# Patch embedding, block-masked attention and a capacity-limited mixture-of-experts layer

A Trainium2 kernel in raw Bass, and a series of changes to it. Each change is traced through the code, then its result is given.

The kernel embeds 16 images as 592 tokens in five token tiles, runs 16-head attention over six groups of up to three images, and sends the tokens through eight experts with 93 slots each. PE does every matrix product and transpose into eight named PSUM banks. The scalar and vector engines empty those banks, while gpsimd computes low-order remainders, normalises attention weights and adds the output bias. The query and key projections form 32 units: 16 run before attention, and the other 16 are spread over the first six attention steps through bank 7. SBUF regions are reused by hand at fixed offsets, and every cross-engine order comes from explicit semaphore counts.

## The inputs

The reference program's inputs, by name, type and shape:

~~~text
x: float32 [16, 3, 96, 96]
L0_tok_W: float32 [256, 768]
L0_tok_b: float32 [256]
L0_tok_class_token: float32 [1, 1, 256]
L0_tok_pos_embedding: float32 [1, 37, 256]
L0_attn_Wq: float32 [256, 1024]
L0_attn_bq: float32 [1024]
L0_attn_Wk: float32 [256, 1024]
L0_attn_bk: float32 [1024]
L0_attn_Wv: float32 [256, 1024]
L0_attn_bv: float32 [1024]
L0_attn_Wo: float32 [1024, 256]
L0_attn_bo: float32 [256]
L0_ffn_router_w: float32 [256, 8]
L0_ffn_router_b: float32 [8]
L0_ffn_w1: float32 [8, 256, 1024]
L0_ffn_b1: float32 [8, 1024]
L0_ffn_w2: float32 [8, 1024, 256]
L0_ffn_b2: float32 [8, 256]
~~~

## The kernel

This version passes the check below. Parts that the changes do not touch are left out, as marked.

~~~python
from contextlib import ExitStack
import concourse.bass as bass
from concourse import mybir
IMAGES, CHANNELS, SIDE, PATCH = 16, 3, 96, 16
GRID = SIDE // PATCH
SEQ = GRID * GRID + 1
TOKENS = IMAGES * SEQ
D = 256
DC = D // 128
PATCH_IN = CHANNELS * PATCH * PATCH
PC = PATCH_IN // 128
HEADS, HD = 16, 64
PAIRS = HEADS * HD // 128
EXPERTS, HIDDEN = 8, 1024
HC = HIDDEN // 128
CAP = -(-TOKENS * 5 // (EXPERTS * 4))
SLOTS = EXPERTS * CAP
HALF_SLOTS = SLOTS // 2
EMB_ROWS = SEQ + 2
TILES = [(s, min(128, TOKENS - s)) for s in range(0, TOKENS, 128)]
NT = len(TILES)
PER = 3
AT = [(s, min(PER * SEQ, TOKENS - s)) for s in range(0, TOKENS, PER * SEQ)]
W3 = PER * SEQ
HALF = TOKENS // 2
EPS = 1e-5
BIG = 2.0 ** 126
C_ID, C_TRI, C_ONE, C_SLOT, C_EXP, C_ML, C_MR, C_EPS, C_END = 0, 128, 256, 384, 480, 488, 600, 712, 720
def build(nc, patches, wT, emb, emb_sel, consts, wq, wk, wv, bqk, bv, wo, bo, rw, rb, w1, b1, w2, b2, out):
    f32, f32r, bf16, u32 = mybir.dt.float32, mybir.dt.float32r, mybir.dt.bfloat16, mybir.dt.uint32
    ALU, ACT, AX = mybir.AluOpType, mybir.ActivationFunctionType, mybir.AxisListType
    ctx = ExitStack()
    with ctx:
        def sem(name):
            return ctx.enter_context(nc.semaphore(name))
        arena = ctx.enter_context(nc.sbuf_tensor("arena", [128, 212736 // 4], f32))
        base = nc.sbuf_base - 212736
        at = [base]
        def region(n_bytes):
            start = at[0]
            at[0] += -(-n_bytes // 32) * 32
            assert at[0] <= base + 212736
            return start
        def sb(name, shape, dt, offset=None):
            n_bytes = 2 if dt == bf16 else 4
            for n in shape[1:]:
                n_bytes *= n
            return nc.alloc_sbuf_tensor_at(name, shape, dt, offset=region(n_bytes) if offset is None else offset)
        EXPERT_BYTES = 4 * (DC * HIDDEN + HC * D)
        r_own = [region(EXPERT_BYTES), region(EXPERT_BYTES)]
        r_qkvw = region(4 * 3 * DC * 1024)
        r_patch = region(4 * (NT * PC * 128 + PC * D))
        r_v = region(4 * len(AT) * 1024)
        r_qk = region(4 * 2 * PAIRS * TOKENS)
        r_e = region(4 * 4 * 8 * W3)
        r_lnT = region(4 * DC * TOKENS)
        r_ot = region(4 * PAIRS * TOKENS)
        w_raw = sb("w_raw", [128, 3, DC, 1024], f32, r_own[0])
        w_hi = sb("w_hi", [128, 3, DC, 1024], f32r, r_qkvw)
        wqk_lo = [sb(f"wqk_lo{o}", [128, 2, DC, 512], f32r, r_ot + o * 4 * PAIRS // 2 * TOKENS) for o in range(2)]
        wv_lo = sb("wv_lo", [128, DC, 1024], f32r, r_e)
        lnT_hi = sb("lnT_hi", [128, DC, TOKENS], f32r, r_lnT)
        lnT_lo = sb("lnT_lo", [128, DC, TOKENS], f32r, r_own[0] + 4 * 3 * DC * 1024)
        b2_sb = sb("b2_sb", [CAP, EXPERTS, D], f32, r_qkvw + EXPERT_BYTES)
        patches_sb = sb("patches_sb", [128, NT, PC, 128], f32, r_patch)
        wT_sb = sb("wT_sb", [128, PC, D], f32, r_patch + 4 * NT * PC * 128)
        v_sb = sb("v_sb", [W3, len(AT), 1024], f32, r_v)
        hidden_sb = sb("hidden_sb", [128, 2, HC, CAP], f32, r_v + EXPERT_BYTES)
        qT_sb = sb("qT_sb", [128, PAIRS, TOKENS], f32, r_qk)
        kT_sb = sb("kT_sb", [128, PAIRS, TOKENS], f32, r_qk + 4 * PAIRS * TOKENS)
        p_sb = sb("p_sb", [128, NT, EXPERTS, CAP], f32r, r_qk)
        pT_sb = sb("pT_sb", [CAP, EXPERTS, TOKENS], f32r, r_qk + 4 * PAIRS * TOKENS)
        e_sb = sb("e_sb", [W3, 2, 2, 4, W3], f32, r_e)
        eT_sb = sb("eT_sb", [W3, 2, 2, 4, W3], f32, r_e + 4 * 16 * W3)
        x_hi = sb("x_hi", [128, NT, D], f32r, r_e)
        x_lo = sb("x_lo", [128, NT, D], f32r, r_e + 4 * NT * D)
        oT_sb = sb("oT_sb", [128, PAIRS, TOKENS], f32, r_ot)
        xe_sb = sb("xe_sb", [128, DC, EXPERTS, CAP], f32, r_ot)
        y_at = r_ot + 4 * DC * SLOTS
        y_sb = sb("y_sb", [CAP, 2, D], f32, y_at)
        y_hi = sb("y_hi", [CAP, 2, D], f32r, y_at + 4 * 2 * D)
        y_lo = sb("y_lo", [CAP, 2, D], f32r, y_at + 4 * 4 * D)
        slot_at = [r_own[0], r_patch, r_v, r_own[1], r_qkvw, r_own[0], r_patch, r_v]
        w1_sb = [sb(f"w1_{e}", [128, DC, HIDDEN], f32, slot_at[e]) for e in range(EXPERTS)]
        w2_sb = [sb(f"w2_{e}", [128, HC, D], f32, slot_at[e] + 4 * DC * HIDDEN) for e in range(EXPERTS)]
        wo_sb = sb("wo_sb", [128, PAIRS, D], f32)
        ones_bf = sb("ones_bf", [128, 128], bf16)
        upto_bf = sb("upto_bf", [128, 128], bf16)
        bv_sb = sb("bv_sb", [W3, 1024], f32)
        bo_sb = sb("bo_sb", [128, D], f32)
        h_sb = sb("h_sb", [128, NT, D], f32)
        ln_sb = sb("ln_sb", [128, 3, D], f32)
        lnT_sb = sb("lnT_sb", [128, DC, TOKENS], f32, r_lnT)
        const_sb = sb("const_sb", [128, C_END], f32)
        maskL = sb("maskL", [128, W3], bf16)
        maskR = sb("maskR", [128, 4, W3], bf16)
        emb_sb = sb("emb_sb", [EMB_ROWS, D], f32)
        sel_sb = sb("sel_sb", [EMB_ROWS, TOKENS], f32)
        bqk_sb = sb("bqk_sb", [128, 2, PAIRS], f32)
        rw_sb = sb("rw_sb", [128, DC, EXPERTS], f32)
        rb_sb = sb("rb_sb", [1, EXPERTS], f32)
        b1_sb = sb("b1_sb", [128, EXPERTS, HC], f32)
# ... lines 103 to 125 left out
        bank = [ctx.enter_context(nc.psum_tensor(f"bank{i}", [128, 512], f32)) for i in range(8)]
# ... lines 127 to 130 left out
        eps = const_sb[:, C_EPS:C_EPS + 1]
        def sems(names):
            return [sem(n) for n in names.split()]
        const_in, emb_in, bv_in, bqk_in, wo_in, bo_in, router_in, b1_in, b2_in = sems(
# ... lines 135 to 143 left out
            "patch_mm ln_T v_mm qk_mm scores_mm e_T pv_mm wo_mm router_mm count_mm dispatch_mm gate_mm "
            "gate_T p_T up_mm down_mm combine_mm y_final")
        (h_ready, std_ready, lnT_hi_ready, lnT_ready, qk0_ready, exp_ready, oT_ready, pT_ready, gate_exp_ready,
         xe0_ready, gate_rows_ready, gelu_ready) = sems(
            "h_ready std_ready lnT_hi_ready lnT_ready qk0_ready exp_ready oT_ready pT_ready gate_exp_ready "
            "xe0_ready gate_rows_ready gelu_ready")
        (bf_ready, stats_ready, mv_ready, rstd_ready, ln_ready, lnT_lo_ready, w_hi_ready, v_ready, qk1_ready,
         max_ready, inv_ready, eT_ready, h2_ready, top_ready, top_at_ready, first_ready, chosen_ready, logits_ready,
         slot_ready, p_ready, shifted_ready, gate_sum_ready, gate_inv_ready, gates_ready, gate_hi_ready,
         gate_lo_ready, xe1_ready, slot_gate_hi_ready, slot_gate_ready, y_biased, y_hi_ready, y_ready, out_ready) = sems(
            "bf_ready stats_ready mv_ready rstd_ready ln_ready lnT_lo_ready w_hi_ready v_ready qk1_ready "
            "max_ready inv_ready eT_ready h2_ready top_ready top_at_ready first_ready chosen_ready logits_ready "
            "slot_ready p_ready shifted_ready gate_sum_ready gate_inv_ready gates_ready gate_hi_ready "
            "gate_lo_ready xe1_ready slot_gate_hi_ready slot_gate_ready y_biased y_hi_ready y_ready out_ready")
        zero_ready, w_lo_ready, hb_ready, norm_ready, x_hi_ready, x_lo_ready, upto_ready = sems(
            "zero_ready w_lo_ready hb_ready norm_ready x_hi_ready x_lo_ready upto_ready")
        V_BANKS, QK_BANKS, LATE_QK_BANK = [0, 1, 2], [3, 4, 7], 7
        EMBED_BANKS = range(NT)
        E_BANKS, OUT_BANK = [4, 5], 6
        WO_BANKS = [7, 7, 0, 7, 3]
        ROUTER_BANKS = [1, 2, 0, 3, 4]
        LOGIT_COLS, COUNT_COLS = slice(0, EXPERTS), slice(EXPERTS, 2 * EXPERTS)
        XE_BANKS = [[0, 1], [2, 7]]
        P_BANK, GATE_BANKS, GATE_T_BANK = 6, [3, 4], 3
        UP_BANKS, DOWN_BANKS = [7, 4], [5, 6]
        def lnT_bank(i):
            return bank[5 + i % 2 if i < NT else 5]
        def score_bank(g, b):
            return bank[2 * (g % 2) + b]
        GROUPS = [(o, a) for o in range(2) for a in range(len(AT))]
        NG = len(GROUPS)
        QK_UNITS = [(pair, which, half) for pair in range(PAIRS) for which in range(2) for half in range(2)]
        EARLY = len(QK_UNITS) // 2
        LATE_AT = [list(range(EARLY + 3 * s, min(EARLY + 3 * s + 3, len(QK_UNITS)))) for s in range(len(AT))]
        WO_AT = {NG - 2 + t: t for t in range(NT - 1)}
        W_PIECES = [(i, c, half) for i in (2, 0, 1) for c in range(DC) for half in range(2)]
        V_PIECES = 4
        def late_unit(step, k):
            units = LATE_AT[step] if step < len(LATE_AT) else []
            return units[k] if k < len(units) else None
        block = ctx.enter_context(nc.Block())
        @block.sync
        def _(sp):
            for i in range(2):
                cs = slice(i * PC // 2, (i + 1) * PC // 2)
                sp.dma_start(patches_sb[:, 0, cs, :], patches[:, 0, cs, :]).then_inc(patch0_in[i], 16)
            for t in range(1, NT):
                sp.dma_start(patches_sb[:, t, :, :], patches[:, t, :, :]).then_inc(patches_in[t], 16)
            for i, w in ((2, wv), (0, wq), (1, wk)):
                sp.dma_start(w_raw[:, i, :, :], w.rearrange("(c p) n -> p c n", p=128)).then_inc(w_in[i], 16)
            sp.dma_start(wo_sb[:, :, :], wo.rearrange("(c p) n -> p c n", p=128)).then_inc(wo_in, 16)
            def load_expert(e):
                sp.dma_start(w1_sb[e][:, :, :], w1[e].rearrange("(c p) n -> p c n", p=128)).then_inc(expert_in[e], 16)
                sp.dma_start(w2_sb[e][:, :, :], w2[e].rearrange("(c p) n -> p c n", p=128)).then_inc(expert_in[e], 16)
            sp.wait_ge(patch_mm, NT)
            load_expert(1)
            sp.wait_ge(w_lo_ready, len(W_PIECES))
            load_expert(0)
            sp.wait_ge(v_mm, 2 * len(AT))
            sp.wait_ge(qk_mm, len(QK_UNITS))
            load_expert(3)
            load_expert(4)
            sp.dma_start(b2_sb[:, :, :], b2.unsqueeze(0).to_broadcast([CAP, EXPERTS, D])).then_inc(b2_in, 16)
            sp.wait_ge(pv_mm, NG)
            load_expert(2)
            for e, used in ((5, 0), (6, 1), (7, 2)):
                sp.wait_ge(down_mm, used + 1)
                load_expert(e)
            for t, (s, n) in enumerate(TILES):
                sp.wait_ge(out_ready, t + 1)
                sp.dma_start(out[s:s + n, :], h_sb[0:n, t, :]).then_inc(out_sent, 16)
            sp.wait_ge(out_sent, 16 * NT)
        @block.gpsimd
        def _(pool):
            pool.dma_start(bv_sb[:, :], bv.unsqueeze(0).to_broadcast([W3, 1024])).then_inc(bv_in, 16)
            pool.dma_start(bqk_sb[:, :, :], bqk).then_inc(bqk_in, 16)
            pool.dma_start(bo_sb[:, :], bo.unsqueeze(0).to_broadcast([128, D])).then_inc(bo_in, 16)
            pool.dma_start(rw_sb[:, :, :], rw.rearrange("(c p) n -> p c n", p=128)).then_inc(router_in, 16)
            pool.dma_start(rb_sb[:, :], rb.unsqueeze(0)).then_inc(router_in, 16)
            pool.dma_start(b1_sb[:, :, :], b1).then_inc(b1_in, 16)
            pool.memset(logits[:, :, :], 0.0).then_inc(zero_ready, 1)
            pool.memset(top8[:, :, :], 0.0).then_inc(zero_ready, 1)
            for k, (i, c, half) in enumerate(W_PIECES):
                cols = slice(half * 512, (half + 1) * 512)
                pool.wait_ge(w_hi_ready, k + 1)
                lo = wv_lo[:, c, cols] if i == 2 else wqk_lo[half][:, i, c, :]
                pool.tensor_tensor(lo, w_raw[:, i, c, cols], w_hi[:, i, c, cols].bitcast(f32), ALU.subtract)\
                    .then_inc(w_lo_ready, 1)
            pool.wait_ge(bo_in, 16)
            for t, (s, n) in enumerate(TILES):
                pool.wait_ge(ln_ready, t + 1)
                pool.tensor_tensor(h_sb[0:n, t, :], h_sb[0:n, t, :], bo_sb[0:n, :], ALU.add).then_inc(hb_ready, 1)
            for g, (o, a) in enumerate(GROUPS):
                n = AT[a][1]
                for b in range(2):
                    pool.wait_ge(inv_ready, 2 * g + b + 1)
                    e = e_sb[0:n, g % 2, b, :, 0:n]
                    pool.tensor_tensor(e, e, row_inv[0:n, g % 2, b, :].unsqueeze(2).to_broadcast([n, 4, n]),
                                       ALU.mult).then_inc(norm_ready, 1)
            def split_x(t):
                n = TILES[t][1]
                x = ln_sb[0:n, (NT + t) % 3, :]
                pool.wait_ge(ln_ready, NT + t + 1)
                pool.tensor_copy(x_hi[0:n, t, :], x).then_inc(x_hi_ready, 1)
                pool.wait_ge(x_hi_ready, t + 1)
                pool.tensor_tensor(x_lo[0:n, t, :], x, x_hi[0:n, t, :].bitcast(f32), ALU.subtract).then_inc(x_lo_ready, 1)
            def sum_chosen(t):
                n = TILES[t][1]
                pool.wait_ge(chosen_ready, t + 1)
                if t == 0:
                    pool.tensor_copy(chosen_upto[:, 0, :], chosen[:, 0, :]).then_inc(upto_ready, 1)
                else:
                    pool.wait_ge(upto_ready, t)
                    pool.tensor_tensor(chosen_upto[:, t, :], chosen_upto[:, t - 1, :], chosen[:, t, :],
                                       ALU.add).then_inc(upto_ready, 1)
            pool.wait_ge(e_T, 2 * NG)
            pool.wait_ge(pv_mm, NG)
            split_x(0)
            split_x(1)
            split_x(2)
            sum_chosen(0)
            split_x(3)
            sum_chosen(1)
            split_x(4)
            sum_chosen(2)
            sum_chosen(3)
        @block.scalar
        def _(act):
            for i in range(2):
                cs = slice(i * PC // 2, (i + 1) * PC // 2)
                act.dma_start(wT_sb[:, cs, :], wT[:, cs, :]).then_inc(wT_in[i], 16)
            act.dma_start(emb_sb[:, :], emb).then_inc(emb_in, 16)
            act.dma_start(sel_sb[:, :], emb_sel).then_inc(emb_in, 16)
            act.dma_start(const_sb[:, :], consts).then_inc(const_in, 16)
            def std_of(i):
                n = TILES[i % NT][1]
                act.wait_ge(mv_ready, i + 1)
                act.activation(std[0:n, i:i + 1], mean_var[0:n, i, 1:2], ACT.Sqrt, bias=eps[0:n, :]).then_inc(std_ready, 1)
            def copy_lnT(i):
                s, n = TILES[i % NT]
                act.wait_ge(ln_T, i + 1)
                src = lnT_bank(i)[:, 0:D].rearrange("p (c n) -> p c n", c=DC)[:, :, 0:n]
                if i < NT:
                    act.activation(lnT_hi[:, :, s:s + n], src, ACT.Copy).then_inc(lnT_hi_ready, 1)
                else:
                    act.activation(lnT_sb[:, :, s:s + n], src, ACT.Copy).then_inc(lnT_ready, 1)
            act.wait_ge(const_in, 16)
            for t, (s, n) in enumerate(TILES):
# ... lines 292 to 304 left out
            def exps(g):
                n = AT[GROUPS[g][1]][1]
                if g >= 2:
                    act.wait_ge(e_T, 2 * (g - 1))
                for b in range(2):
                    act.wait_ge(max_ready, 2 * g + b + 1)
                    for j in range(4):
                        act.activation(e_sb[0:n, g % 2, b, j, 0:n], score_bank(g, b)[0:n, j * W3:j * W3 + n], ACT.Exp,
                                       bias=neg_max[0:n, g % 2, b, j:j + 1],
                                       accum_out=row_sum[0:n, g % 2, b, j:j + 1]).then_inc(exp_ready, 1)
            def copy_oT(g):
                o, a = GROUPS[g]
                s, n = AT[a]
                act.wait_ge(pv_mm, g + 1)
                act.activation(oT_sb[:, 4 * o:4 * o + 4, s:s + n],
                               bank[OUT_BANK][:, 0:4 * W3].rearrange("p (j n) -> p j n", j=4)[:, :, 0:n],
                               ACT.Copy).then_inc(oT_ready, 1)
# ... lines 322 to 336 left out
            def copy_pT(t, q):
                s, n = TILES[t]
                act.wait_ge(p_T, 2 * t + q + 1)
                act.activation(pT_sb[:, 4 * q:4 * q + 4, s:s + n],
                               bank[P_BANK][0:CAP, :].rearrange("p (e n) -> p e n", e=4)[:, :, 0:n],
                               ACT.Copy).then_inc(pT_ready, 1)
# ... lines 343 to 372 left out
        def _(dve):
            def moments(i):
                t = i % NT
                n = TILES[t][1]
                dve.bn_stats(stats[0:n, i, :], h_sb[0:n, t, :]).then_inc(stats_ready, 1)
                dve.wait_ge(stats_ready, i + 1)
                dve.bn_aggr(mean_var[0:n, i, :], stats[0:n, i, :]).then_inc(mv_ready, 1)
            def normalise(i):
                t = i % NT
                n = TILES[t][1]
                dve.wait_ge(std_ready, i + 1)
                dve.reciprocal(rstd[0:n, i:i + 1], std[0:n, i:i + 1]).then_inc(rstd_ready, 1)
                dve.wait_ge(rstd_ready, i + 1)
                if i >= 3:
                    dve.wait_ge(ln_T, i - 2)
                if i >= NT + 3:
                    dve.wait_ge(x_lo_ready, i - NT - 2)
                dve.tensor_scalar(ln_sb[0:n, i % 3, :], h_sb[0:n, t, :], mean_var[0:n, i, 0:1],
                                  rstd[0:n, i:i + 1], ALU.subtract, ALU.mult).then_inc(ln_ready, 1)
            def lnT_low(t):
                s, n = TILES[t]
                dve.wait_ge(lnT_hi_ready, t + 1)
                dve.tensor_tensor(lnT_lo[:, :, s:s + n],
                                  lnT_bank(t)[:, 0:D].rearrange("p (c n) -> p c n", c=DC)[:, :, 0:n],
                                  lnT_hi[:, :, s:s + n].bitcast(f32), ALU.subtract).then_inc(lnT_lo_ready, 1)
            def weight_high(k):
                i, c, half = W_PIECES[k]
                cols = slice(half * 512, (half + 1) * 512)
                dve.wait_ge(w_in[i], 16)
                dve.tensor_copy(w_hi[:, i, c, cols], w_raw[:, i, c, cols]).then_inc(w_hi_ready, 1)
            for t in range(NT):
                dve.wait_ge(h_ready, t + 1)
                moments(t)
                if t >= 1:
                    lnT_low(t - 1)
                normalise(t)
                if t == 2:
                    dve.wait_ge(const_in, 16)
                    for j in range(4):
                        dve.tensor_copy(maskR[:, j, :], const_sb[:, C_MR:C_MR + W3]).then_inc(bf_ready, 1)
                    dve.tensor_copy(maskL[:, :], const_sb[:, C_ML:C_ML + W3]).then_inc(bf_ready, 1)
                    dve.tensor_copy(ones_bf[:, :], ones).then_inc(bf_ready, 1)
                    dve.tensor_copy(upto_bf[:, :], const_sb[:, C_TRI:C_TRI + 128]).then_inc(bf_ready, 1)
                if t == 3:
                    for k in range(V_PIECES):
                        weight_high(k)
            lnT_low(NT - 1)
            dve.wait_ge(bv_in, 16)
            for u in range(2 * len(AT)):
                a, half = u // 2, u % 2
                n = AT[a][1]
                if V_PIECES + u < len(W_PIECES):
                    weight_high(V_PIECES + u)
# ... lines 426 to 428 left out
            def row_max(g):
                n = AT[GROUPS[g][1]][1]
                for b in range(2):
                    dve.wait_ge(scores_mm, 2 * g + b + 1)
                    if g >= 2:
                        dve.wait_ge(exp_ready, 8 * (g - 2) + 4 * (b + 1))
                    dve.tensor_reduce(neg_max[0:n, g % 2, b, :],
                                      score_bank(g, b)[0:n, 0:4 * W3].rearrange("p (j n) -> p j n", j=4)[:, :, 0:n],
                                      AX.X, ALU.max, negate=True).then_inc(max_ready, 1)
            def copy_eT(g):
                n = AT[GROUPS[g][1]][1]
                if g >= 2:
                    dve.wait_ge(pv_mm, g - 1)
                for b in range(2):
                    dve.wait_ge(e_T, 2 * g + b + 1)
                    dve.tensor_copy(eT_sb[0:n, g % 2, b, :, 0:n],
                                    bank[E_BANKS[b]][0:n, 0:4 * W3].rearrange("p (j n) -> p j n", j=4)[:, :, 0:n])\
                       .then_inc(eT_ready, 1)
            def inverse_sums(g):
                n = AT[GROUPS[g][1]][1]
                for b in range(2):
                    dve.wait_ge(exp_ready, 8 * g + 4 * (b + 1))
                    if g >= 2:
                        dve.wait_ge(norm_ready, 2 * (g - 2) + b + 1)
                    dve.reciprocal(row_inv[0:n, g % 2, b, :], row_sum[0:n, g % 2, b, :]).then_inc(inv_ready, 1)
            def late_qk(u):
                if u is not None:
                    pair, which, half = QK_UNITS[u]
                    dve.wait_ge(qk_mm, u + 1)
                    dve.tensor_scalar((qT_sb, kT_sb)[which][:, pair, half * HALF:(half + 1) * HALF],
                                      bank[LATE_QK_BANK][:, 0:HALF], bqk_sb[:, which, pair:pair + 1], None,
                                      ALU.add).then_inc(qk1_ready, 1)
            def residual(t):
                s, n = TILES[t]
                dve.wait_ge(wo_mm, t + 1)
                dve.wait_ge(hb_ready, t + 1)
                dve.tensor_tensor(h_sb[0:n, t, :], h_sb[0:n, t, :], bank[WO_BANKS[t]][0:n, 0:D], ALU.add)\
                   .then_inc(h2_ready, 1)
                dve.wait_ge(h2_ready, t + 1)
                moments(NT + t)
            dve.wait_ge(bqk_in, 16)
            for step in range(NG + 2):
                if step < NG:
                    row_max(step)
                late_qk(late_unit(step, 0))
                if step in WO_AT:
                    residual(WO_AT[step])
                if 1 <= step <= NG:
                    copy_eT(step - 1)
                late_qk(late_unit(step, 1))
                if step < NG:
                    inverse_sums(step)
                late_qk(late_unit(step, 2))
                if step == NG:
# ... lines 483 to 498 left out
            def place(t):
                n = TILES[t][1]
                dve.wait_ge(count_mm, t + 1)
                dve.wait_ge(chosen_ready, t + 1)
                dve.tensor_tensor(slot[0:n, t, :], bank[ROUTER_BANKS[t]][0:n, COUNT_COLS], chosen[0:n, t, :],
                                  ALU.mult).then_inc(slot_ready, 1)
                dve.wait_ge(slot_ready, t + 1)
                dve.tensor_tensor(p_sb[0:n, t, :, :], slot_no[0:n, :].unsqueeze(1).to_broadcast([n, EXPERTS, CAP]),
                                  slot[0:n, t, :].unsqueeze(2).to_broadcast([n, EXPERTS, CAP]),
                                  ALU.is_equal).then_inc(p_ready, 1)
# ... lines 509 to 522 left out
            dve.tensor_tensor(shifted[:, :, :], logits[:, :, :], top8[:, :, 0:1].to_broadcast([128, NT, EXPERTS]),
                              ALU.subtract).then_inc(shifted_ready, 1)
            place(3)
            place(4)
# ... lines 527 to 536 left out
            dve.tensor_tensor(gate_parts[:, :, 1, :], gates[:, :, :], gate_parts[:, :, 0, :].bitcast(f32),
                              ALU.subtract).then_inc(gate_lo_ready, 1)
            dve.wait_ge(dispatch_mm, NT)
            for half in range(2):
                dve.tensor_copy(xe_sb[:, 1, 4 * half:4 * half + 4, :],
                                bank[XE_BANKS[1][half]][:, 0:HALF_SLOTS].rearrange("p (e c) -> p e c", e=4))\
                   .then_inc(xe1_ready, 1)
            dve.wait_ge(gate_T, 1)
            picked = bank[GATE_T_BANK][0:CAP, 0:EXPERTS * 2 * EXPERTS]
            step_e = 2 * EXPERTS + 1
            dve.tensor_copy(slot_gate_hi[:, :], picked[:, 0::step_e]).then_inc(slot_gate_hi_ready, 1)
            dve.wait_ge(slot_gate_hi_ready, 1)
            dve.tensor_tensor(slot_gate[:, :], slot_gate_hi[:, :], picked[:, EXPERTS::step_e], ALU.add)\
               .then_inc(slot_gate_ready, 1)
            dve.wait_ge(slot_gate_ready, 1)
            dve.wait_ge(b2_in, 16)
            for e in range(EXPERTS):
                dve.wait_ge(down_mm, e + 1)
                if e >= 2:
                    dve.wait_ge(y_ready, e - 1)
                dve.tensor_tensor(y_sb[:, e % 2, :], bank[DOWN_BANKS[e % 2]][0:CAP, 0:D], b2_sb[:, e, :],
                                  ALU.add).then_inc(y_biased, 1)
                dve.wait_ge(y_biased, e + 1)
                if e >= 2:
                    dve.wait_ge(combine_mm, e - 1)
                dve.tensor_scalar(y_hi[:, e % 2, :], y_sb[:, e % 2, :], slot_gate[:, e:e + 1], None,
                                  ALU.mult).then_inc(y_hi_ready, 1)
                dve.wait_ge(y_hi_ready, e + 1)
                dve.scalar_tensor_tensor(y_lo[:, e % 2, :], y_sb[:, e % 2, :], slot_gate[:, e:e + 1],
                                         y_hi[:, e % 2, :].bitcast(f32), ALU.mult, ALU.subtract).then_inc(y_ready, 1)
            for t, (s, n) in enumerate(TILES):
                dve.wait_ge(y_final, t // 2 + 1)
                dve.tensor_tensor(h_sb[0:n, t, :], h_sb[0:n, t, :], bank[t // 2][0:n, (t % 2) * D:(t % 2 + 1) * D],
                                  ALU.add).then_inc(out_ready, 1)
        @block.tensor
        def _(pe):
            mm = pe.matmul
            def embed(t):
# ... lines 575 to 583 left out
                if t == 0:
                    pe.wait_ge(emb_in, 32)
                mm(dst, sel_sb[:, s:s + n], emb_sb[:, :], start=False, stop=True).then_inc(patch_mm, 1)
            def transpose_ln(i):
                t = i % NT
                n = TILES[t][1]
                pe.wait_ge(ln_ready, i + 1)
                if 2 <= i < NT:
                    pe.wait_ge(lnT_lo_ready, i - 1)
                if i > NT:
                    pe.wait_ge(lnT_ready, i - NT)
                for c in range(DC):
                    last = pe.transpose(lnT_bank(i)[:, c * 128:c * 128 + n], ln_sb[0:n, i % 3, c * 128:(c + 1) * 128],
                                        ident[0:n, 0:n])
                last.then_inc(ln_T, 1)
            def project_v(a):
                s, n = AT[a]
                pe.wait_ge(lnT_lo_ready, (s + n - 1) // 128 + 1)
                for half in range(2):
# ... lines 603 to 606 left out
                    for c in range(DC):
                        parts = ((lnT_hi, w_hi[:, 2, c, cols]), (lnT_hi, wv_lo[:, c, cols]), (lnT_lo, w_hi[:, 2, c, cols]))
                        for k, (x, w) in enumerate(parts):
                            last = mm(bank[V_BANKS[u % 3]][0:n, :], x[:, c, s:s + n], w,
                                      start=c == 0 and k == 0, stop=c == DC - 1 and k == 2)
                    last.then_inc(v_mm, 1)
            def project_qk(u):
                if u is None:
                    return
                pair, which, half = QK_UNITS[u]
                if u < EARLY:
                    dst = bank[QK_BANKS[u % 3]][:, 0:HALF]
                    if u >= 3:
                        pe.wait_ge(qk0_ready, u - 2)
                else:
                    dst = bank[LATE_QK_BANK][:, 0:HALF]
                    if u == EARLY:
                        pe.wait_ge(qk0_ready, EARLY)
                    else:
                        pe.wait_ge(qk1_ready, u - EARLY)
                tokens, rows = slice(half * HALF, (half + 1) * HALF), slice(pair * 128, (pair + 1) * 128)
                lo_rows = slice(pair % 4 * 128, (pair % 4 + 1) * 128)
                for c in range(DC):
                    hi, lo = w_hi[:, which, c, rows], wqk_lo[pair // 4][:, which, c, lo_rows]
                    for k, (w, x) in enumerate(((hi, lnT_hi), (hi, lnT_lo), (lo, lnT_hi))):
                        last = mm(dst, w, x[:, c, tokens], start=c == 0 and k == 0, stop=c == DC - 1 and k == 2)
                last.then_inc(qk_mm, 1)
            embed(0)
            pe.wait_ge(const_in, 16)
            for t in range(1, NT):
                embed(t)
                transpose_ln(t - 1)
            pe.wait_ge(w_lo_ready, V_PIECES)
            pe.wait_ge(h_ready, NT)
            project_v(0)
            transpose_ln(NT - 1)
            for a in range(1, len(AT)):
                project_v(a)
            pe.wait_ge(w_lo_ready, len(W_PIECES))
            for u in range(EARLY):
                project_qk(u)
            def scores(g):
                o, a = GROUPS[g]
                s, n = AT[a]
                masked = n > SEQ
                both = [slice(0, 64), slice(64, 128)]
                for b, rows in enumerate(both):
                    if g >= 2:
                        pe.wait_ge(exp_ready, 8 * (g - 2) + 4 * (b + 1))
                    if masked:
                        mm(score_bank(g, b)[0:n, 0:4 * W3], maskL[rows, :], maskR[rows, :, :].rearrange("p j n -> p (j n)"),
                           start=True, stop=False)
                for j in range(4):
                    for b, rows in enumerate(both):
                        last = mm(score_bank(g, b)[0:n, j * W3:j * W3 + n], qT_sb[rows, 4 * o + j, s:s + n],
                                  kT_sb[rows, 4 * o + j, s:s + n], start=not masked, stop=j == 3 or not masked)
                        if j == 3:
                            last.then_inc(scores_mm, 1)
            def transpose_e(g):
                n = AT[GROUPS[g][1]][1]
                for b in range(2):
                    pe.wait_ge(norm_ready, 2 * g + b + 1)
                    if g >= 1:
                        pe.wait_ge(eT_ready, 2 * (g - 1) + b + 1)
                    for j in range(4):
                        last = pe.transpose(bank[E_BANKS[b]][0:n, j * W3:j * W3 + n], e_sb[0:n, g % 2, b, j, 0:n],
                                            ident[0:n, 0:n])
                    last.then_inc(e_T, 1)
# ... lines 675 to 687 left out
            def project_out(t):
                s, n = TILES[t]
                pe.wait_ge(oT_ready, len(AT) + (s + n - 1) // W3 + 1)
                if WO_BANKS[t] == 7:
                    if t == 0:
                        pe.wait_ge(qk1_ready, len(QK_UNITS) - EARLY)
                    else:
                        pe.wait_ge(h2_ready, t if t == 1 else t - 1)
                else:
                    pe.wait_ge(exp_ready, 8 * (NG - 1) if WO_BANKS[t] < 2 else 8 * NG)
                for c in range(PAIRS):
                    last = mm(bank[WO_BANKS[t]][0:n, 0:D], oT_sb[:, c, s:s + n], wo_sb[:, c, :],
                              start=c == 0, stop=c == PAIRS - 1)
                last.then_inc(wo_mm, 1)
            def route(t):
                s, n = TILES[t]
                pe.wait_ge(lnT_ready, t + 1)
                if ROUTER_BANKS[t] == 0:
                    pe.wait_ge(h2_ready, 3)
                if ROUTER_BANKS[t] == 3:
                    pe.wait_ge(h2_ready, 5)
                dst = bank[ROUTER_BANKS[t]][0:n, LOGIT_COLS]
                for c in range(DC):
                    mm(dst, lnT_sb[:, c, s:s + n], rw_sb[:, c, :], start=c == 0, stop=False)
                mm(dst, ones[0:1, 0:n], rb_sb[:, :], start=False, stop=True).then_inc(router_mm, 1)
            def count(t):
                n = TILES[t][1]
                pe.wait_ge(logits_ready, t + 1)
                dst = bank[ROUTER_BANKS[t]][0:n, COUNT_COLS]
                if t:
                    pe.wait_ge(upto_ready, t)
                    mm(dst, ones_bf[:, 0:n], chosen_upto[:, t - 1, :], start=True, stop=False)
                mm(dst, upto_bf[0:n, 0:n], chosen[0:n, t, :], start=t == 0, stop=True).then_inc(count_mm, 1)
            def dispatch(t):
                n = TILES[t][1]
                pe.wait_ge(p_ready, t + 1)
                pe.wait_ge(x_lo_ready, t + 1)
                for c in range(DC):
                    for half in range(2):
                        for part in (x_hi, x_lo):
                            last = mm(bank[XE_BANKS[c][half]][:, 0:HALF_SLOTS], part[0:n, t, c * 128:(c + 1) * 128],
                                      p_sb[0:n, t, 4 * half:4 * half + 4, :].rearrange("p e c -> p (e c)"),
                                      start=t == 0 and part is x_hi, stop=t == NT - 1 and part is x_lo)
                last.then_inc(dispatch_mm, 1)
            def transpose_p(t, q):
                n = TILES[t][1]
                pe.wait_ge(p_ready, t + 1)
                if t or q:
                    pe.wait_ge(pT_ready, 2 * t + q)
                for k in range(4):
                    last = pe.transpose(bank[P_BANK][0:CAP, k * 128:k * 128 + n],
                                        p_sb[0:n, t, 4 * q + k, :].bitcast(f32), ident[0:n, 0:n])
                last.then_inc(p_T, 1)
            for step in range(NG + 2):
                if step == 0:
                    pe.wait_ge(bf_ready, 7)
                    pe.wait_ge(v_ready, 2 * len(AT))
                    pe.wait_ge(qk0_ready, EARLY)
                    pe.wait_ge(lnT_lo_ready, NT)
                    pe.wait_ge(wo_in, 16)
                if step == len(AT):
                    pe.wait_ge(qk1_ready, len(QK_UNITS) - EARLY)
                if step < NG:
                    scores(step)
                project_qk(late_unit(step, 0))
                if step in WO_AT:
                    project_out(WO_AT[step])
                if 1 <= step <= NG:
                    transpose_e(step - 1)
                project_qk(late_unit(step, 1))
                if step == NG + 1:
                    pe.wait_ge(eT_ready, 2 * NG)
                    transpose_ln(NT)
                if step >= 2:
# ... lines 762 to 796 left out
            pe.wait_ge(slot_ready, NT)
            pe.wait_ge(gate_lo_ready, 1)
            for half in range(2):
                for t, (s, n) in enumerate(TILES):
                    last = mm(bank[GATE_BANKS[half]][0:2 * EXPERTS, 0:HALF_SLOTS],
                              gate_parts[0:n, t, :, :].rearrange("p a e -> p (a e)"),
                              p_sb[0:n, t, 4 * half:4 * half + 4, :].rearrange("p e c -> p (e c)"),
                              start=t == 0, stop=t == NT - 1)
            last.then_inc(gate_mm, 1)
            transpose_p(4, 1)
            def up(e):
                pe.wait_ge(expert_in[e], 32)
                if e % 4 == 0:
                    pe.wait_ge(xe0_ready, e // 4 + 1)
                    pe.wait_ge(xe1_ready, 2)
                for q in range(2):
                    if e >= 1:
                        pe.wait_ge(gelu_ready, 8 * (e - 1) + 4 * (q + 1))
                    elif q == 1:
                        pe.wait_ge(gate_rows_ready, 2)
                    for k in range(4):
                        hc = 4 * q + k
                        for c in range(DC):
                            last = mm(bank[UP_BANKS[q]][:, k * CAP:(k + 1) * CAP], w1_sb[e][:, c, hc * 128:(hc + 1) * 128],
                                      xe_sb[:, c, e, :], start=c == 0, stop=c == DC - 1)
                    last.then_inc(up_mm, 1)
            def down(e):
                if e < 2:
                    pe.wait_ge(pT_ready, 2 * NT)
                if e >= 2:
                    pe.wait_ge(y_biased, e - 1)
                for c in range(HC):
                    pe.wait_ge(gelu_ready, 8 * e + c + 1)
                    last = mm(bank[DOWN_BANKS[e % 2]][0:CAP, 0:D], hidden_sb[:, e % 2, c, :], w2_sb[e][:, c, :],
                              start=c == 0, stop=c == HC - 1)
                last.then_inc(down_mm, 1)
            def combine(e):
                pe.wait_ge(y_ready, e + 1)
                if e == 0:
                    pe.wait_ge(xe0_ready, 2)
                for t, (s, n) in enumerate(TILES):
                    for part in (y_hi, y_lo):
                        last = mm(bank[t // 2][0:n, (t % 2) * D:(t % 2 + 1) * D], pT_sb[:, e, s:s + n], part[:, e % 2, :],
                                  start=e == 0 and part is y_hi and t % 2 == 0,
                                  stop=e == EXPERTS - 1 and part is y_lo and (t % 2 == 1 or t == NT - 1),
                                  skip_group_check=True)
                    if e == EXPERTS - 1 and (t % 2 == 1 or t == NT - 1):
                        last.then_inc(y_final, 1)
                if e < EXPERTS - 1:
                    last.then_inc(combine_mm, 1)
            up(0)
            for e in range(EXPERTS):
                last = pe.transpose(bank[GATE_T_BANK][0:CAP, e * 2 * EXPERTS:(e + 1) * 2 * EXPERTS], gate_rows[:, e, :],
                                    ident[0:2 * EXPERTS, 0:2 * EXPERTS])
            last.then_inc(gate_T, 1)
            up(1)
            down(0)
# ... lines 854 to 879 left out
def kernel(x, L0_tok_W, L0_tok_b, L0_tok_class_token, L0_tok_pos_embedding, L0_attn_Wq, L0_attn_bq, L0_attn_Wk,
# ... lines 881 to 905 left out
    args = [nc.dram_tensor(k, a.shape, mybir.dt.from_np(a.dtype), kind="ExternalInput").ap() for k, a in arrays.items()]
    out = nc.dram_tensor("out", (TOKENS, D), mybir.dt.float32, kind="ExternalOutput").ap()
# ... lines 908 to 911 left out
~~~

## The check

Each version is built for the chip and then run in the instruction-level simulator with its race detector on. The run must end, and the outputs must be finite and agree with the reference within bounds. A version can fail by a data race (a PSUM bank conflict among them), a semaphore race, a deadlock, NaN or inf, wrong values, a read of memory that it has not written, or a refusal by the build. The simulator fills memory that was never written with NaN and refuses most reads of bytes that still belong to an earlier tile.

## Change 1, to the kernel above

~~~diff
--- before.py
+++ after.py
@@ -406,14 +406,14 @@
                 if t >= 1:
                     lnT_low(t - 1)
                 normalise(t)
-                if t == 2:
+                if t == 3:
                     dve.wait_ge(const_in, 16)
                     for j in range(4):
                         dve.tensor_copy(maskR[:, j, :], const_sb[:, C_MR:C_MR + W3]).then_inc(bf_ready, 1)
                     dve.tensor_copy(maskL[:, :], const_sb[:, C_ML:C_ML + W3]).then_inc(bf_ready, 1)
                     dve.tensor_copy(ones_bf[:, :], ones).then_inc(bf_ready, 1)
                     dve.tensor_copy(upto_bf[:, :], const_sb[:, C_TRI:C_TRI + 128]).then_inc(bf_ready, 1)
-                if t == 3:
+                if t == 2:
                     for k in range(V_PIECES):
                         weight_high(k)
             lnT_low(NT - 1)
@@ -468,9 +468,12 @@
                 moments(NT + t)
             dve.wait_ge(bqk_in, 16)
             for step in range(NG + 2):
+                if step == 0:
+                    late_qk(late_unit(0, 0))
                 if step < NG:
                     row_max(step)
-                late_qk(late_unit(step, 0))
+                if step:
+                    late_qk(late_unit(step, 0))
                 if step in WO_AT:
                     residual(WO_AT[step])
                 if 1 <= step <= NG:
@@ -621,7 +624,7 @@
                 else:
                     dst = bank[LATE_QK_BANK][:, 0:HALF]
                     if u == EARLY:
-                        pe.wait_ge(qk0_ready, EARLY)
+                        pe.wait_ge(qk0_ready, EARLY - 1)
                     else:
                         pe.wait_ge(qk1_ready, u - EARLY)
                 tokens, rows = slice(half * HALF, (half + 1) * HALF), slice(pair * 128, (pair + 1) * 128)
@@ -740,6 +743,7 @@
                 last.then_inc(p_T, 1)
             for step in range(NG + 2):
                 if step == 0:
+                    project_qk(late_unit(0, 0))
                     pe.wait_ge(bf_ready, 7)
                     pe.wait_ge(v_ready, 2 * len(AT))
                     pe.wait_ge(qk0_ready, EARLY)
@@ -749,7 +753,8 @@
                     pe.wait_ge(qk1_ready, len(QK_UNITS) - EARLY)
                 if step < NG:
                     scores(step)
-                project_qk(late_unit(step, 0))
+                if step:
+                    project_qk(late_unit(step, 0))
                 if step in WO_AT:
                     project_out(WO_AT[step])
                 if 1 <= step <= NG:
~~~

The change builds the masks at t == 3 and runs the first `weight_high` pieces at t == 2, and moves the first late projection and its `late_qk` ahead of `scores(0)` and `row_max(0)`, waiting for `qk0_ready` at `EARLY - 1`. Two things are to be checked: whether that count covers the last early unit in bank 7, and whether PE can issue that projection without waiting for `row_max(0)`.

`QK_BANKS[u % 3]` puts early units 2, 5, 8, 11 and 14 into bank 7; unit 15 has remainder 0 and uses bank 3. `qk0_ready` counts units, since `pe.wait_ge(qk0_ready, u - 2)` lets unit u reuse the bank of unit u - 3. With `EARLY` = 16 the new wait asks for 15, which includes unit 14, so unit 16 writes bank 7 after its last early reader.

On PE the call now stands ahead of `scores(0)`. Its operands are covered: `project_v(5)` waited for `lnT_lo_ready` 5, and `pe.wait_ge(w_lo_ready, len(W_PIECES))` asked for 12. The kernel above needs all 16 `qk0_ready` increments before `scores(0)`, and `row_max(0)` waits for `scores_mm`, so those increments never hang on `row_max(0)`. Unit 16 brings `qk_mm` to 17, `late_qk` runs, and `row_max(0)` follows.

The swapped blocks keep their counts. The masks give `bf_ready` 4 + 1 + 1 + 1 = 7, and the four pieces wait for `w_in[2]`, whose load SP issues before its first wait.

Verdict: it passes the check.

Result: the version passed the check.

## Change 2, on top of change 1

~~~diff
--- before.py
+++ after.py
@@ -170,7 +170,7 @@
             return bank[5 + i % 2 if i < NT else 5]
         def score_bank(g, b):
             return bank[2 * (g % 2) + b]
-        GROUPS = [(o, a) for o in range(2) for a in range(len(AT))]
+        GROUPS = [(0, len(AT) - 1)] + [(0, a) for a in range(len(AT) - 1)] + [(1, a) for a in range(len(AT))]
         NG = len(GROUPS)
         QK_UNITS = [(pair, which, half) for pair in range(PAIRS) for which in range(2) for half in range(2)]
         EARLY = len(QK_UNITS) // 2
@@ -468,12 +468,9 @@
                 moments(NT + t)
             dve.wait_ge(bqk_in, 16)
             for step in range(NG + 2):
-                if step == 0:
-                    late_qk(late_unit(0, 0))
                 if step < NG:
                     row_max(step)
-                if step:
-                    late_qk(late_unit(step, 0))
+                late_qk(late_unit(step, 0))
                 if step in WO_AT:
                     residual(WO_AT[step])
                 if 1 <= step <= NG:
~~~

The change puts the last token group of the first head half at the front of `GROUPS`, and has the vector engine run `late_qk(late_unit(0, 0))` after `row_max(0)`. Two things are to be checked: whether the `oT_ready` count in `project_out` still covers every group that its token tile needs, and whether PE reaches `scores(0)` without needing the `qk1_ready` increment of that `late_qk`.

`GROUPS` has 12 entries. Indices 0 to 5 hold all six groups of head half 0, and indices 6 to 11 hold (1, 0) to (1, 5) in their old places. `copy_oT` adds one per group, and `project_out` waits for `len(AT) + (s + n - 1) // W3 + 1`. The tiles end at tokens 127, 255, 383, 511 and 591, which gives 8, 9, 10, 11 and 12. Each count contains the whole first half and the second half through the tile's last group, so the order inside the first half does not matter.

PE issues unit 16 ahead of the step 0 waits, on `qk0_ready` 15. The waits before `scores(0)` are on `bf_ready`, `v_ready`, `qk0_ready`, `lnT_lo_ready` and `wo_in`. Group (0, 5) has n = 37, so `masked` is false, and `g >= 2` is false. Pairs 0 to 3 come from early units.

So `scores_mm` reaches 2 without `qk1_ready`. `row_max(0)` finishes, `late_qk` finds `qk_mm` at 17, and unit 17, the first to wait for `qk1_ready` 1, stands behind `scores(0)`.

Verdict: it passes the check.

Result: the version passed the check.

## Change 3, on top of change 1

This one passes the check and is taken as given; a later change starts from it.

~~~diff
--- before.py
+++ after.py
@@ -80,10 +80,15 @@
         y_sb = sb("y_sb", [CAP, 2, D], f32, y_at)
         y_hi = sb("y_hi", [CAP, 2, D], f32r, y_at + 4 * 2 * D)
         y_lo = sb("y_lo", [CAP, 2, D], f32r, y_at + 4 * 4 * D)
+        hidden_hi = sb("hidden_hi", [128, 2, HC, CAP], f32r, y_at + 4 * 6 * D)
+        hidden_lo = sb("hidden_lo", [128, 2, HC, CAP], f32r, r_v + EXPERT_BYTES)
         slot_at = [r_own[0], r_patch, r_v, r_own[1], r_qkvw, r_own[0], r_patch, r_v]
         w1_sb = [sb(f"w1_{e}", [128, DC, HIDDEN], f32, slot_at[e]) for e in range(EXPERTS)]
         w2_sb = [sb(f"w2_{e}", [128, HC, D], f32, slot_at[e] + 4 * DC * HIDDEN) for e in range(EXPERTS)]
-        wo_sb = sb("wo_sb", [128, PAIRS, D], f32)
+        w2_lo = [sb(f"w2_lo{e}", [128, HC, D], f32r, slot_at[e] + 4 * DC * HIDDEN) for e in range(EXPERTS)]
+        r_wo = region(4 * PAIRS * D)
+        wo_sb = sb("wo_sb", [128, PAIRS, D], f32, r_wo)
+        w2_hi = [sb(f"w2_hi{i}", [128, HC, D], f32r, r) for i, r in enumerate((r_wo, r_e))]
         ones_bf = sb("ones_bf", [128, 128], bf16)
         upto_bf = sb("upto_bf", [128, 128], bf16)
         bv_sb = sb("bv_sb", [W3, 1024], f32)
@@ -150,13 +155,15 @@
         (bf_ready, stats_ready, mv_ready, rstd_ready, ln_ready, lnT_lo_ready, w_hi_ready, v_ready, qk1_ready,
          max_ready, inv_ready, eT_ready, h2_ready, top_ready, top_at_ready, first_ready, chosen_ready, logits_ready,
          slot_ready, p_ready, shifted_ready, gate_sum_ready, gate_inv_ready, gates_ready, gate_hi_ready,
-         gate_lo_ready, xe1_ready, slot_gate_hi_ready, slot_gate_ready, y_biased, y_hi_ready, y_ready, out_ready) = sems(
+         gate_lo_ready, xe1_ready, slot_gate_hi_ready, slot_gate_ready, hidden_hi_ready, hidden_ready,
+         y_biased, y_hi_ready, y_ready, out_ready) = sems(
             "bf_ready stats_ready mv_ready rstd_ready ln_ready lnT_lo_ready w_hi_ready v_ready qk1_ready "
             "max_ready inv_ready eT_ready h2_ready top_ready top_at_ready first_ready chosen_ready logits_ready "
             "slot_ready p_ready shifted_ready gate_sum_ready gate_inv_ready gates_ready gate_hi_ready "
-            "gate_lo_ready xe1_ready slot_gate_hi_ready slot_gate_ready y_biased y_hi_ready y_ready out_ready")
-        zero_ready, w_lo_ready, hb_ready, norm_ready, x_hi_ready, x_lo_ready, upto_ready = sems(
-            "zero_ready w_lo_ready hb_ready norm_ready x_hi_ready x_lo_ready upto_ready")
+            "gate_lo_ready xe1_ready slot_gate_hi_ready slot_gate_ready hidden_hi_ready hidden_ready "
+            "y_biased y_hi_ready y_ready out_ready")
+        zero_ready, w_lo_ready, hb_ready, norm_ready, x_hi_ready, x_lo_ready, upto_ready, w2_hi_ready, w2_lo_ready = sems(
+            "zero_ready w_lo_ready hb_ready norm_ready x_hi_ready x_lo_ready upto_ready w2_hi_ready w2_lo_ready")
         V_BANKS, QK_BANKS, LATE_QK_BANK = [0, 1, 2], [3, 4, 7], 7
         EMBED_BANKS = range(NT)
         E_BANKS, OUT_BANK = [4, 5], 6
@@ -170,7 +177,7 @@
             return bank[5 + i % 2 if i < NT else 5]
         def score_bank(g, b):
             return bank[2 * (g % 2) + b]
-        GROUPS = [(o, a) for o in range(2) for a in range(len(AT))]
+        GROUPS = [(0, len(AT) - 1)] + [(0, a) for a in range(len(AT) - 1)] + [(1, a) for a in range(len(AT))]
         NG = len(GROUPS)
         QK_UNITS = [(pair, which, half) for pair in range(PAIRS) for which in range(2) for half in range(2)]
         EARLY = len(QK_UNITS) // 2
@@ -267,6 +274,20 @@
             split_x(4)
             sum_chosen(2)
             sum_chosen(3)
+            for e in range(EXPERTS):
+                pool.wait_ge(expert_in[e], 32)
+                if e == 0:
+                    pool.wait_ge(wo_mm, NT)
+                elif e == 1:
+                    pool.wait_ge(dispatch_mm, NT)
+                else:
+                    pool.wait_ge(down_mm, e - 1)
+                for k in range(2):
+                    cs = slice(k * HC // 2, (k + 1) * HC // 2)
+                    pool.tensor_copy(w2_hi[e % 2][:, cs, :], w2_sb[e][:, cs, :]).then_inc(w2_hi_ready, 1)
+                    pool.wait_ge(w2_hi_ready, 2 * e + k + 1)
+                    pool.tensor_tensor(w2_lo[e][:, cs, :], w2_sb[e][:, cs, :], w2_hi[e % 2][:, cs, :].bitcast(f32),
+                                       ALU.subtract).then_inc(w2_lo_ready, 1)
         @block.scalar
         def _(act):
             for i in range(2):
@@ -553,7 +574,18 @@
                .then_inc(slot_gate_ready, 1)
             dve.wait_ge(slot_gate_ready, 1)
             dve.wait_ge(b2_in, 16)
+            def split_hidden(e):
+                for q in range(2):
+                    cs = slice(q * HC // 2, (q + 1) * HC // 2)
+                    dve.wait_ge(gelu_ready, 8 * e + 4 * (q + 1))
+                    dve.tensor_copy(hidden_hi[:, e % 2, cs, :], hidden_sb[:, e % 2, cs, :]).then_inc(hidden_hi_ready, 1)
+                    dve.wait_ge(hidden_hi_ready, 2 * e + q + 1)
+                    dve.tensor_tensor(hidden_lo[:, e % 2, cs, :], hidden_sb[:, e % 2, cs, :],
+                                      hidden_hi[:, e % 2, cs, :].bitcast(f32), ALU.subtract).then_inc(hidden_ready, 1)
+            split_hidden(0)
             for e in range(EXPERTS):
+                if e + 1 < EXPERTS:
+                    split_hidden(e + 1)
                 dve.wait_ge(down_mm, e + 1)
                 if e >= 2:
                     dve.wait_ge(y_ready, e - 1)
@@ -831,9 +863,14 @@
                 if e >= 2:
                     pe.wait_ge(y_biased, e - 1)
                 for c in range(HC):
-                    pe.wait_ge(gelu_ready, 8 * e + c + 1)
-                    last = mm(bank[DOWN_BANKS[e % 2]][0:CAP, 0:D], hidden_sb[:, e % 2, c, :], w2_sb[e][:, c, :],
-                              start=c == 0, stop=c == HC - 1)
+                    if c % (HC // 2) == 0:
+                        k = c // (HC // 2)
+                        pe.wait_ge(hidden_ready, 2 * e + k + 1)
+                        pe.wait_ge(w2_lo_ready, 2 * e + k + 1)
+                    hi, lo = hidden_hi[:, e % 2, c, :], hidden_lo[:, e % 2, c, :]
+                    for k, (x, w) in enumerate(((hi, w2_hi[e % 2]), (hi, w2_lo[e]), (lo, w2_hi[e % 2]))):
+                        last = mm(bank[DOWN_BANKS[e % 2]][0:CAP, 0:D], x, w[:, c, :],
+                                  start=c == 0 and k == 0, stop=c == HC - 1 and k == 2)
                 last.then_inc(down_mm, 1)
             def combine(e):
                 pe.wait_ge(y_ready, e + 1)
~~~

## Change 4, to the kernel above

~~~diff
--- before.py
+++ after.py
@@ -413,7 +413,7 @@
                     dve.tensor_copy(maskL[:, :], const_sb[:, C_ML:C_ML + W3]).then_inc(bf_ready, 1)
                     dve.tensor_copy(ones_bf[:, :], ones).then_inc(bf_ready, 1)
                     dve.tensor_copy(upto_bf[:, :], const_sb[:, C_TRI:C_TRI + 128]).then_inc(bf_ready, 1)
-                if t == 3:
+                if t == 2:
                     for k in range(V_PIECES):
                         weight_high(k)
             lnT_low(NT - 1)
@@ -468,9 +468,12 @@
                 moments(NT + t)
             dve.wait_ge(bqk_in, 16)
             for step in range(NG + 2):
+                if step == 0:
+                    late_qk(late_unit(0, 0))
                 if step < NG:
                     row_max(step)
-                late_qk(late_unit(step, 0))
+                if step:
+                    late_qk(late_unit(step, 0))
                 if step in WO_AT:
                     residual(WO_AT[step])
                 if 1 <= step <= NG:
~~~

The change runs the first `weight_high` pieces at t == 2, after the mask copies, and has the vector engine run `late_qk(late_unit(0, 0))` before `row_max(0)`. Two things are to be checked: whether PE reaches the matching `project_qk` without needing anything from `row_max(0)`, and whether the earlier `weight_high` pieces still wait for their `w_in` loads.

On PE step 0 the matching call stands directly behind `scores(0)`. The waits before it are `bf_ready` 7, `v_ready` 12, `qk0_ready` 16, `lnT_lo_ready` 5 and `wo_in` 16; the DVE counts among them come from DVE work ahead of the step loop. Inside `scores(0)` the wait for `exp_ready` applies only to `g >= 2`, so no count that follows `row_max(0)` is needed. Unit 16 then takes `pe.wait_ge(qk0_ready, EARLY)`, already met, and raises `qk_mm` to 17.

DVE, held at `dve.wait_ge(qk_mm, u + 1)` with u = 16, goes on, reads bank 7 and raises `qk1_ready` to 1. `row_max(0)` follows with `scores_mm` already on its way, and unit 17 on PE has the `qk1_ready` 1 it waits for.

The first four entries of `W_PIECES` have i = 2, and every `weight_high` keeps `dve.wait_ge(w_in[i], 16)`. SP issues that load before its first wait, `sp.wait_ge(patch_mm, NT)`, so the wait on DVE at t == 2 is for a transfer that SP issues without waiting for any engine. `r_qkvw` holds no other tensor then.

Verdict: it passes the check.

Result: the version passed the check.

## Change 5, on top of change 1

~~~diff
--- before.py
+++ after.py
@@ -170,7 +170,7 @@
             return bank[5 + i % 2 if i < NT else 5]
         def score_bank(g, b):
             return bank[2 * (g % 2) + b]
-        GROUPS = [(o, a) for o in range(2) for a in range(len(AT))]
+        GROUPS = [(0, len(AT) - 1)] + [(0, a) for a in range(len(AT) - 1)] + [(1, a) for a in range(len(AT))]
         NG = len(GROUPS)
         QK_UNITS = [(pair, which, half) for pair in range(PAIRS) for which in range(2) for half in range(2)]
         EARLY = len(QK_UNITS) // 2
@@ -753,8 +753,7 @@
                     pe.wait_ge(qk1_ready, len(QK_UNITS) - EARLY)
                 if step < NG:
                     scores(step)
-                if step:
-                    project_qk(late_unit(step, 0))
+                project_qk(late_unit(step, 0))
                 if step in WO_AT:
                     project_out(WO_AT[step])
                 if 1 <= step <= NG:
~~~

The change puts the last token group of the first head half at the front of `GROUPS`, and makes the `project_qk(late_unit(step, 0))` call after `scores` run at every step. Two things are to be checked: whether the `oT_ready` count in `project_out` covers every group its tile needs, and whether `qk_mm` at `u + 1` means that bank 7 holds late unit `u`.

Index 0 of `GROUPS` is (0, 5), indices 1 to 5 are (0, 0) to (0, 4), and indices 6 to 11 are (1, 0) to (1, 5). `project_out` waits for `oT_ready` 8, 9, 10, 11 and 12 for the five tiles. Each count holds all six groups of the first half plus the second half through the tile's last group, so this place holds.

In the version it starts from, PE issues unit 16 ahead of the step 0 waits, and `if step:` keeps the loop from issuing it again. Without that line unit 16 runs a second time behind `scores(0)`. It waits only for `qk0_ready` at `EARLY - 1`, long met, and not for `qk1_ready`. DVE starts step 0 with `late_qk` for unit 16, whose `qk_mm` 17 the first pass already gives. Its read of bank 7 and the second pass's writes are unordered: a data race.

The second pass also makes `qk_mm` 18, so `late_qk` for unit 17 can take unit 16's product. That read stands later on DVE, behind `row_max(0)`, so the race comes first.

Verdict: it fails with a data race.

Result: the version failed with a data race.

~~~text
PsumBankConflict: PSUM bank conflict (core 0): DVE READ(bank7) and the earlier PE WRITE(bank7) both use PSUM bank 7, partitions 0-31, and nothing orders them: the earlier instruction is PE instruction #233 and engine DVE is only synchronized with PE instructions through #219. Two engines may not access one 2048-byte PSUM bank within the same 32-partition quadrant at the same time, reads included and whether or not their bytes overlap (here partitions 0-127 on PE and 0-127 on DVE): the bank is one single-ported RAM per partition and the hardware does not arbitrate. On trn2 the NEFF runs to completion and NRT reports TRAINIUM_NC_ERROR_TYPE_PSUM_COLLISION (NRT_EXEC_COMPLETED_WITH_ERR, code 1004), a colliding read can return corrupted data and a colliding Activation or DVE write is mostly dropped; measured for every pairing of a PE write, an Activation read or write and a DVE read or write in one block, clean across quadrants and across banks. Order the two with a semaphore wait, or put them on different banks. (neuron-cc's scheduler fences such pairs, in a pass concourse does not run; Tile serializes the accesses to each PSUM bank.)
[cut]
~~~

## Change 6, on top of change 3

~~~diff
--- before.py
+++ after.py
@@ -574,18 +574,7 @@
                .then_inc(slot_gate_ready, 1)
             dve.wait_ge(slot_gate_ready, 1)
             dve.wait_ge(b2_in, 16)
-            def split_hidden(e):
-                for q in range(2):
-                    cs = slice(q * HC // 2, (q + 1) * HC // 2)
-                    dve.wait_ge(gelu_ready, 8 * e + 4 * (q + 1))
-                    dve.tensor_copy(hidden_hi[:, e % 2, cs, :], hidden_sb[:, e % 2, cs, :]).then_inc(hidden_hi_ready, 1)
-                    dve.wait_ge(hidden_hi_ready, 2 * e + q + 1)
-                    dve.tensor_tensor(hidden_lo[:, e % 2, cs, :], hidden_sb[:, e % 2, cs, :],
-                                      hidden_hi[:, e % 2, cs, :].bitcast(f32), ALU.subtract).then_inc(hidden_ready, 1)
-            split_hidden(0)
             for e in range(EXPERTS):
-                if e + 1 < EXPERTS:
-                    split_hidden(e + 1)
                 dve.wait_ge(down_mm, e + 1)
                 if e >= 2:
                     dve.wait_ge(y_ready, e - 1)
@@ -863,14 +852,9 @@
                 if e >= 2:
                     pe.wait_ge(y_biased, e - 1)
                 for c in range(HC):
-                    if c % (HC // 2) == 0:
-                        k = c // (HC // 2)
-                        pe.wait_ge(hidden_ready, 2 * e + k + 1)
-                        pe.wait_ge(w2_lo_ready, 2 * e + k + 1)
-                    hi, lo = hidden_hi[:, e % 2, c, :], hidden_lo[:, e % 2, c, :]
-                    for k, (x, w) in enumerate(((hi, w2_hi[e % 2]), (hi, w2_lo[e]), (lo, w2_hi[e % 2]))):
-                        last = mm(bank[DOWN_BANKS[e % 2]][0:CAP, 0:D], x, w[:, c, :],
-                                  start=c == 0 and k == 0, stop=c == HC - 1 and k == 2)
+                    pe.wait_ge(gelu_ready, 8 * e + c + 1)
+                    last = mm(bank[DOWN_BANKS[e % 2]][0:CAP, 0:D], hidden_sb[:, e % 2, c, :], w2_sb[e][:, c, :],
+                              start=c == 0, stop=c == HC - 1)
                 last.then_inc(down_mm, 1)
             def combine(e):
                 pe.wait_ge(y_ready, e + 1)
~~~

The change removes `split_hidden` and has `down` multiply `hidden_sb` by `w2_sb` in one product per chunk again, waiting on `gelu_ready`; the gpsimd loop over `w2_hi` and `w2_lo` stays. Two things are to be checked: whether `w2_sb[e]` holds the loaded weights throughout `down(e)`, and whether `load_expert` refills a slot only after the gpsimd loop has finished with it.

`w2_lo[e]` and `w2_sb[e]` share the offset `slot_at[e] + 4 * DC * HIDDEN` and have 8192 bytes each. For e = 0 gpsimd starts when `expert_in[0]` is 32 and `wo_mm` is 5, copies chunks 0 to 3 into `w2_hi[0]`, and subtracts into `w2_lo[0]`, on top of the loaded weights. `down(0)` now reads `w2_sb[0][:, 0, :]` after `pT_ready` 10 and `gelu_ready` 1, with `expert_in[0]` taken in `up(0)`. The gpsimd loop raises none of these, and `w2_lo_ready` has no waiter left. PE's read and gpsimd's write of the same bytes are unordered, so the product can take remainders in place of weights: a data race.

`load_expert(5)` fills `r_own[0]`, the slot of expert 0, after `down_mm` 1. In the version it starts from, `down(0)` waited for `w2_lo_ready` 2, so `down_mm` 1 implied that gpsimd was done. Now it does not, and the load can overwrite `w2_sb[0]` under gpsimd. This second fault needs a finished `down(0)`, so the read inside `down(0)` is met first.

Verdict: it fails with a data race.

Result: the version failed with a data race.

~~~text
RaceCondition: Single-core race (core 0)
READ(w2_0_84) without proper synchronization with prior op WRITE(w2_lo0_92) which is Pool instruction #70, but this READ is only synchronized with Pool instructions through #68.
Prior Instruction I-321 :  PL TensorTensor wait:S[w2_hi_ready]>=1 out=[dt.float32r@w2_lo0_92_set:[[2048, 128], [1, 1024]]] in=[dt.float32@w2_0_84_set:[[2048, 128], [1, 1024]], dt.float32@w2_hi0_101_set:[[2048, 128], [1, 1024]]] op=AluOpType.subtract  update:S[w2_lo_ready]++1
Current Instruction I-2366 :  PE Matmult wait:S[gelu_ready]>=1 out=[dt.float32@bank5_set:[[512, 93], [1, 256]]] in=[dt.float32@w2_0_84_set:[[2048, 128], [1, 256]], dt.float32@hidden_sb_60_set:[[1488, 128], [1, 93]]] start_tensor_calc=True stop_tensor_calc=False tile_size=(128, 128) tile_position=(0, 0) 
~~~
